# A change to a kernel

A Trainium2 kernel in raw Bass. Each change is traced through the code before it is run; then its result is given, and at the end why.

## The inputs

From the reference program:

~~~python
kernel_name = 'mk_adaln_d4_jaxref_r8_5d3a4a'
~~~

The reference program's inputs, by name, type and shape:

~~~text
L0_attn_x: float32 [1, 1024, 256]
L0_attn_Wq: float32 [1024, 256]
L0_attn_Wkv: float32 [2048, 256]
L0_attn_q_scale: float32 [128]
L0_attn_k_scale: float32 [128]
L0_attn_Wg: float32 [8, 256]
L0_attn_bg: float32 [8]
L0_attn_Wo: float32 [256, 1024]
L0_ffn_W_q: float32 [256, 128]
L0_ffn_keys: float32 [2, 64, 64]
L0_ffn_down_embed: float32 [512, 256]
L0_ffn_up_embed: float32 [512, 256]
L0_ffn_gate_w: float32 [256, 1024]
L0_ffn_up_w: float32 [256, 1024]
L0_ffn_down_w: float32 [1024, 256]
L0_c: float32 [1, 256]
L0_wmod: float32 [256, 1536]
L1_attn_Wq: float32 [256, 256]
L1_attn_bq: float32 [256]
L1_attn_Wk: float32 [256, 256]
L1_attn_bk: float32 [256]
L1_attn_Wv: float32 [256, 256]
L1_attn_bv: float32 [256]
L1_attn_Wbeta: float32 [256, 2]
L1_attn_bbeta: float32 [2]
L1_attn_Walpha: float32 [256, 2]
L1_attn_balpha: float32 [2]
L1_ffn_gate_weight: float32 [64, 256]
L1_ffn_gate_up_proj: float32 [64, 192, 256]
L1_ffn_down_proj: float32 [64, 256, 96]
L1_ffn_similarity: float32 [64, 64]
L1_c: float32 [1, 256]
L1_wmod: float32 [256, 1536]
L2_attn_Wq: float32 [256, 256]
L2_attn_Wk: float32 [256, 256]
L2_attn_Wv: float32 [256, 256]
L2_attn_Wo: float32 [256, 256]
L2_attn_conv_w: float32 [256, 1, 4]
L2_attn_conv_b: float32 [256]
L2_attn_Wig: float32 [256, 256]
L2_attn_big: float32 [256]
L2_attn_Wog: float32 [256, 256]
L2_attn_bog: float32 [256]
L2_attn_Wg: float32 [256, 16]
L2_attn_bg: float32 [16]
L2_attn_vnw: float32 [16]
L2_attn_vnb: float32 [16]
L2_attn_mnw: float32 [16]
L2_attn_mnb: float32 [16]
L2_attn_gnw: float32 [256]
L2_attn_gnb: float32 [256]
L2_attn_ln1w: float32 [256]
L2_attn_ln1b: float32 [256]
L2_attn_ln2w: float32 [256]
L2_attn_ln2b: float32 [256]
L2_attn_Wgate: float32 [256, 1024]
L2_attn_Wval: float32 [256, 1024]
L2_attn_Wout: float32 [1024, 256]
L2_ffn_gate_weight: float32 [8, 256]
L2_ffn_gate_w: float32 [8, 176, 256]
L2_ffn_up_w: float32 [8, 176, 256]
L2_ffn_down_w: float32 [8, 256, 176]
L2_ffn_sh_gate_w: float32 [352, 256]
L2_ffn_sh_up_w: float32 [352, 256]
L2_ffn_sh_down_w: float32 [256, 352]
L2_c: float32 [1, 256]
L2_wmod: float32 [256, 1536]
L3_attn_Wq: float32 [256, 2048]
L3_attn_Wk: float32 [256, 2048]
L3_attn_Wv: float32 [256, 2048]
L3_attn_Wo: float32 [2048, 256]
L3_attn_betas: float32 [1, 16, 1, 128]
L3_ffn_gate_w: float32 [8, 256]
L3_ffn_W: float32 [256, 256]
L3_ffn_atoms: float32 [64, 2048]
L3_ffn_expert_atom_weights: float32 [8, 64]
L3_ffn_importance: float32 [8, 2048]
L3_ffn_mask_idx: int32 [2048]
L3_c: float32 [1, 256]
L3_wmod: float32 [256, 1536]
~~~

## The kernel

This version passes the check below. Parts that the changes do not touch are left out, as marked.

~~~python
from contextlib import ExitStack, contextmanager
import numpy as np
import concourse.bass as bass
import concourse.mybir as mybir
F32 = mybir.dt.float32
F32R = mybir.dt.float32r
I32 = mybir.dt.int32
ACT = mybir.ActivationFunctionType
ALU = mybir.AluOpType
AX = mybir.AxisListType
P = 128
T = 1024
D = 256
DB = D // P
CH = 512
NCH = T // CH
TT = T // P
# ... lines 18 to 23 left out
    def link(self, eng, ins):
        ins.then_inc(self.sem, 1)
        self.k += 1
        if self.turn is None:
            self.done, self.k = self.done + 1, 0
            eng.wait_ge(self.sem, self.done)
        else:
            eng.wait_ge(self.sem, self.turn * self.each + (self.done + self.k))
# ... lines 32 to 36 left out
class Core:
    def __init__(self, nc, ctx, dram):
# ... lines 39 to 44 left out
        self.zeros = ctx.enter_context(nc.sbuf_tensor("zeros", [P, CH], F32))
        self.mean_w = ctx.enter_context(nc.sbuf_tensor("mean_w", [P, P], F32))
        self.eps = ctx.enter_context(nc.sbuf_tensor("eps", [P, 4], F32))
        self.bank = ctx.enter_context(nc.psum_tensor("bank", [P, 8, CH], F32))
        self.dve_chain = Chain(self.sem("dve_step"))
        self.act_chain = Chain(self.sem("act_step"))
        self.pool_chain = Chain(self.sem("pool_step"))
        self.calls = {}
    def sem(self, name):
        if self.local is None:
            return self.ctx.enter_context(self.nc.semaphore(name))
# ... lines 56 to 64 left out
    def idle_products(self, pe, count, bank=7):
# ... lines 66 to 76 left out
def chunk(c):
    return slice(c * CH, (c + 1) * CH)
def tile(t):
    return slice(t * P, (t + 1) * P)
# ... lines 81 to 97 left out
class Modulations:
# ... lines 99 to 113 left out
    def on_scalar(self, act, layers):
        for n in layers:
            act.wait_ge(self.w_in[n], 16)
            for b in range(DB):
                act.activation(self.w[n][:, b], self.w[n][:, b], ACT.Identity,
# ... lines 119 to 131 left out
    def finish(self, dve, layers, bank):
        k, step, first, count = self.k, self.k.dve_chain, layers[0], len(layers)
# ... lines 134 to 137 left out
        dve.sem_inc(self.copied, 1)
        for at in (SCALE_A, SCALE_B):
            s = mod[:, :, at:at + DB]
            step.link(dve, dve.tensor_scalar(s, s, 1.0, None, ALU.add))
        for at in (GATE_A, GATE_B):
# ... lines 143 to 173 left out
class LayerNorm:
    PIECES = 4
    W = T // PIECES
    def __init__(self, k, ctx, src, dst, scale, shift):
        self.k, self.src, self.dst, self.scale, self.shift = k, src, dst, scale, shift
        self.at = self.PIECES * k.calls.setdefault("layernorms", 0)
# ... lines 180 to 183 left out
        self.rs = ctx.enter_context(k.nc.sbuf_tensor(f"ln_rstd{self.at}", [P, T], F32))
    def piece(self, p):
        return slice(p * self.W, (p + 1) * self.W)
    def wait(self, eng, c=NCH - 1):
        for b in range(DB):
            eng.wait_ge(self.s[f"out_b{b}"], self.at + (c + 1) * self.PIECES // NCH)
    def on_tensor(self, pe):
        k, s = self.k, self.s
        for p in range(self.PIECES):
            for b in range(DB):
                last = pe.matmul(k.bank[:, p, 0:self.W], k.mean_w[:], self.src[:, b, self.piece(p)], start=(b == 0),
                                 stop=(b == DB - 1))
            last.then_inc(s["mean_ready"], 1)
        for p in range(self.PIECES):
            pe.wait_ge(s["squared"], self.at + p + 1)
            for b in range(DB):
                last = pe.matmul(k.bank[:, p, self.W:2 * self.W], k.mean_w[:], self.sq[:, b, self.piece(p)],
# ... lines 201 to 203 left out
    def on_vector(self, dve):
        k, s, dst = self.k, self.s, self.dst
        for p in range(self.PIECES):
            dve.wait_ge(s["mean_ready"], self.at + p + 1)
            dve.tensor_tensor(dst[:, :, self.piece(p)], self.src[:, :, self.piece(p)],
                              over(k.bank[:, p, 0:self.W], DB), ALU.subtract).then_inc(s["centered"], 1)
# ... lines 210 to 213 left out
        for p in range(self.PIECES):
            dve.wait_ge(s["root_ready"], self.at + p + 1)
            for b in (1, 0):
                dve.scalar_tensor_tensor(dst[:, b, self.piece(p)], dst[:, b, self.piece(p)], self.scale[:, b:b + 1],
                                         self.rs[:, self.piece(p)], ALU.mult, ALU.mult
# ... lines 219 to 222 left out
    def on_scalar(self, act):
        k, s, rs = self.k, self.s, self.rs
# ... lines 225 to 229 left out
        def shift_second(p):
            act.wait_ge(s["scaled_b1"], self.at + p + 1)
            act.activation(self.dst[:, 1, self.piece(p)], self.dst[:, 1, self.piece(p)], ACT.Identity,
                           bias=self.shift[:, 1:2]).then_inc(s["out_b1"], 1)
        for p in range(self.PIECES):
            act.wait_ge(s["var_ready"], self.at + p + 1)
            k.act_chain.link(act, act.activation(rs[:, self.piece(p)], k.bank[:, p, self.W:2 * self.W], ACT.Ln,
                                                 bias=k.eps[:, 0:1]))
            act.activation(rs[:, self.piece(p)], rs[:, self.piece(p)], ACT.Exp, scale=-0.5
# ... lines 239 to 258 left out
def gated_units(k, name, weights, units, gate, src=None, rows=None, turn=1, rows_per_turn=0, owner=None,
# ... lines 260 to 262 left out
    norm = route.norm if route else norm
    pairs = units // 2
    weighted = rows is not None
# ... lines 266 to 278 left out
    with ExitStack() as ctx:
        def sb(n, shape, dt=F32):
            return ctx.enter_context(nc.sbuf_tensor(f"{name}_{n}", shape, dt))
# ... lines 282 to 284 left out
        s = sb("s", [P, NCH, CH])
        a = sb("a", [P, NCH, CH])
        a_hi, a_lo = (sb("a_" + n, [P, NCH, CH], F32R) for n in ("hi", "lo"))
# ... lines 288 to 290 left out
        with nc.Block() as block:
            @block.sync
            def _(sp):
                def load_rows(dst, ready, g, j):
                    for p0, p1, r in owner(j):
                        sp.dma_start(dst[p0:p1], rows[bass.ds(g * rows_per_turn + r, 1)].to_broadcast(
# ... lines 297 to 329 left out
            def _(pool):
                def low_parts(u, half, out):
                    pool.wait_ge(in_hi_ready, u + 1)
                    pool.tensor_tensor(wi_lo[:, half], w[:, half, w_in_part], wi_hi[:, half].bitcast(F32),
                                       ALU.subtract).then_inc(in_split, 1)
                    pool.wait_ge(out_hi_ready, u + 1)
                    pool.tensor_tensor(wo_lo[:, out], w[:, half, w_out_part], wo_hi[:, out].bitcast(F32),
                                       ALU.subtract).then_inc(out_split, 1)
                if weighted:
                    route.on_pool(pool)
                for u in range(kept):
                    low_parts(u, u % 2, 2 + u)
                with pool.Fori(first_pair, pairs) as i:
                    for half in range(2):
                        low_parts(i * 2 + half, half, half)
            @block.tensor
            def _(pe):
# ... lines 347 to 353 left out
                def up(at, n, begin=False):
# ... lines 355 to 357 left out
                    if begin:
# ... lines 359 to 407 left out
            def _(act):
                def high_in(at, unit):
                    half = unit % 2
                    act.wait_ge(loaded[half], at * 32 + (32 + 32 * (unit // 2)))
                    act.activation(wi_hi[:, half], w[:, half, w_in_part], ACT.Identity).then_inc(in_hi_ready, 1)
                def high_out(at, unit, out):
                    half = unit % 2
                    act.wait_ge(loaded[half], at * 32 + (32 + 32 * (unit // 2)))
                    act.activation(wo_hi[:, out], w[:, half, w_out_part], ACT.Identity).then_inc(out_hi_ready, 1)
# ... lines 417 to 420 left out
                def high_act(at, n, values, first=False):
# ... lines 422 to 424 left out
                    act.activation(a_hi[:, n % 2, :], values, ACT.Identity).then_inc(hi_ready, 1)
# ... lines 426 to 434 left out
                if weighted:
                    route.on_scalar(act, -1)
                    for c in range(NCH):
                        norm.wait(act, c)
                        act.activation(src_hi[:, :, chunk(c)], src[:, :, chunk(c)], ACT.Identity
# ... lines 440 to 455 left out
                else:
# ... lines 457 to 459 left out
                    for c in range(NCH):
                        if norm:
                            norm.wait(act, c)
                        act.activation(src_hi[:, :, chunk(c)], src[:, :, chunk(c)], ACT.Identity
# ... lines 464 to 470 left out
            def _(dve):
# ... lines 472 to 491 left out
                def pair(i, first):
                    for n in range(4):
# ... lines 494 to 500 left out
                        else:
                            dve.sem_inc(gated, 1)
# ... lines 503 to 537 left out
def owners(f, count=2):
    def pieces(j):
        out, at = [], j * P
        while at < (j + 1) * P:
            end = min((at // f + 1) * f, (j + 1) * P)
            out.append((at - j * P, end - j * P, at // f))
            at = end
        if len(out) == 1:
            out = [(0, P // 2, out[0][2]), (P // 2, P, out[0][2])]
        assert len(out) == count
        return out
    return pieces
def l0_attention(k, norm):
    nc, d = k.nc, k.dram
# ... lines 552 to 564 stand in the diff
        def sb(n, shape, dt=F32):
            return ctx.enter_context(nc.sbuf_tensor("l0_" + n, shape, dt))
        wv = sb("wv", [P, DB, H * P])
        wv_hi, wv_lo = (sb("wv_" + n, [P, DB, H * P], F32R) for n in ("hi", "lo"))
        h_hi, h_lo = (sb("h_" + n, [P, DB, T], F32R) for n in ("hi", "lo"))
        w = sb("w", [P, 2, DB, 2 * P])
        w_hi, w_lo = (sb("w_" + n, [P, 2, DB, 2 * P], F32R) for n in ("hi", "lo"))
        wo = sb("wo", [P, H, D])
        wg = sb("wg", [P, DB, H])
# ... lines 574 to 579 stand in the diff
        rn = sb("rn", [P, 4, CH])
        mask = sb("mask", [P, TT, P])
# ... lines 582 to 588 stand in the diff
            def _(sp):
                sp.dma_start(w[:, 0], d["l0_wqk"][0].rearrange("(b p) n -> p b n", p=P)).then_inc(w_in[0], 16)
                sp.dma_start(wv[:], d["l0_wv"].rearrange("(b p) n -> p b n", p=P)).then_inc(s["v_w_in"], 16)
                sp.dma_start(wg[:], d["l0_wg"].rearrange("(b p) n -> p b n", p=P)).then_inc(s["v_w_in"], 16)
# ... lines 593 to 595 left out
                sp.dma_start(wo[:], d["l0_wo"].rearrange("(h p) n -> p h n", p=P)).then_inc(s["wo_in"], 16)
                for h in range(2, H):
                    sp.wait_ge(s["w_split"], h - 1)
# ... lines 599 to 601 left out
            def _(pool):
                step = k.pool_chain
                def low_parts(h):
                    pool.wait_ge(s["w_hi_ready"], h + 1)
                    pool.tensor_tensor(w_lo[:, h % 2], w[:, h % 2], w_hi[:, h % 2].bitcast(F32), ALU.subtract
                                       ).then_inc(s["w_split"], 1)
                step.link(pool, pool.memset(qk[:, :, 0:W], 0.0))
                step.link(pool, pool.memset(mask[:, TT - 1], 0.0))
                for rows, cols, sign in ((EVEN, EVEN, 1), (EVEN, ODD, -1), (ODD, EVEN, -1), (ODD, ODD, 1)):
                    part = mask[rows, TT - 1, cols]
                    step.link(pool, pool.affine_select(out=part, in_=part, compare_op=ALU.is_ge, fill=NEG, base=0,
                                                       pattern=[[-sign, W]], channel_multiplier=sign))
                step.link(pool, pool.tensor_copy(mask[:, 0:TT - 1], over(mask[:, TT - 1], TT - 1)))
                step.link(pool, pool.memset(mask[EVEN, 0, ODD], NEG))
                pool.sem_inc(s["mask_ready"], 1)
# ... lines 617 to 623 stand in the diff
                norm.on_tensor(pe)
                pe.wait_ge(s["v_w_in"], 48)
                for t in range(TT):
                    if t % (TT // NCH) == 0:
# ... lines 628 to 632 left out
                def project(n, h):
                    pe.wait_ge(s["w_split"], h + 1)
                    if h:
                        pe.wait_ge(s[side[n] + "_normed"], 2 * h)
                    for c in range(NCH):
                        if h == 0 and n == 0:
                            pe.wait_ge(s["h_split"], c + 1)
# ... lines 640 to 645 left out
                def values(t):
                    for n in range(2):
                        j = 2 * t + n
                        if j >= 2:
                            pe.wait_ge(s["v_copied"], j - 1)
# ... lines 651 to 656 left out
                def square_sums(n, h, banks):
                    for c in range(NCH):
                        pe.wait_ge(s[side[n] + "_squared"], 2 * h + c + 1)
                        pe.matmul(k.bank[:, banks[c], :], k.ones[:], sq[:, 2 * n + c, :], start=True, stop=True
                                  ).then_inc(s[side[n] + "_summed"], 1)
                def scores(h):
# ... lines 663 to 669 stand in the diff
                            width = cols.stop - cols.start
                            last = pe.matmul(out[rows, cols], qk[:, 0, at + rows.start:at + rows.stop],
# ... lines 672 to 693 stand in the diff
                    for t in range(4 * part, 4 * part + 4):
                        last = pe.transpose(k.bank[:, TURN[part], tile(t % 4)], sc[:, t, :], k.ident[:])
# ... lines 696 to 704 stand in the diff
                project(0, 0)
                project(1, 0)
                pe.wait_ge(s["wv_split"], 1)
                values(0)
                pe.wait_ge(s["gate_one"], 1)
                square_sums(0, 0, SUMS[0:2])
# ... lines 711 to 713 left out
                square_sums(1, 0, SUMS[0:2])
# ... lines 715 to 717 left out
                pe.wait_ge(s["v_copied"], 2 * TT)
                for h in range(H):
                    scores(h)
                    if h + 1 < H:
# ... lines 722 to 725 left out
                        square_sums(0, h + 1, SUMS[0:2])
                        pe.wait_ge(s["scores_read"], 2 * h + 2)
                        square_sums(1, h + 1, SUMS[2:4])
                    for c in range(NCH):
# ... lines 730 to 733 left out
                        else:
                            pe.wait_ge(s["pt_second_copied"], h)
                        if h:
                            mix_values(h - 1, c, MIX[c])
# ... lines 738 to 750 stand in the diff
                pe.wait_ge(s["wo_in"], 16)
                for m in range(DB):
                    project_out((H - 2,), m)
                for m in range(DB):
# ... lines 755 to 757 left out
            def _(act):
                step = k.act_chain
                def high_parts(h):
# ... lines 761 to 763 left out
                    act.activation(w_hi[:, h % 2], w[:, h % 2], ACT.Identity).then_inc(s["w_hi_ready"], 1)
                def values_copy(j):
                    act.wait_ge(s["v_ready"], j + 1)
                    act.activation(v[:, j // 2, chunk(j % 2)], k.bank[:, j % 2, :], ACT.Identity
                                   ).then_inc(s["v_copied"], 1)
# ... lines 769 to 775 left out
                    step.link(act, act.activation(both, both, ACT.Ln, scale=65536.0))
                    act.activation(both, both, ACT.Exp, scale=-0.5).then_inc(s[side[n] + "_root"], 1)
                def exponentials(h, part):
                    act.wait_ge(s["best_ready"], 2 * h + part + 1)
# ... lines 780 to 789 stand in the diff
                norm.on_scalar(act)
                act.preload_act_table_set(EXP_LN)
                for c in range(NCH):
                    norm.wait(act, c)
                    act.activation(h_hi[:, :, chunk(c)], k.h[:, :, chunk(c)], ACT.Identity
                                   ).then_inc(s["h_hi_ready"], 1)
# ... lines 796 to 814 left out
                for h in range(H):
# ... lines 816 to 818 left out
                    if h + 1 < H:
                        for c in range(NCH):
                            square(1, h + 1, c)
                    exponentials(h, 1)
# ... lines 823 to 833 stand in the diff
                    if h + 2 < H:
# ... lines 835 to 841 stand in the diff
                step = k.dve_chain
                for c in range(NCH):
                    dve.wait_ge(s["h_hi_ready"], c + 1)
                    dve.tensor_tensor(h_lo[:, :, chunk(c)], k.h[:, :, chunk(c)], h_hi[:, :, chunk(c)].bitcast(F32),
                                      ALU.subtract).then_inc(s["h_split"], 1)
# ... lines 847 to 858 left out
                def clamp(n, h, banks):
                    for c in range(NCH):
                        dve.wait_ge(s[side[n] + "_summed"], 2 * h + c + 1)
                        dve.tensor_scalar(rn[:, 2 * n + c, :], k.bank[:, banks[c], :], 1.0e-24, None, ALU.max
                                          ).then_inc(s[side[n] + "_clamped"], 1)
                def normalise(n, h):
                    dve.wait_ge(s[side[n] + "_root"], h + 1)
                    for c in range(NCH):
                        dve.scalar_tensor_tensor(qk[:, n, W + c * CH:W + (c + 1) * CH], k.bank[:, 4 + 2 * n + c, :],
                                                 scales[:, n:n + 1], rn[:, 2 * n + c, :], ALU.mult, ALU.mult
                                                 ).then_inc(s[side[n] + "_normed"], 1)
                def read_scores(h, part):
                    four = slice(4 * part, 4 * part + 4)
                    dve.wait_ge(s["scores_ready"], 2 * h + part + 1)
                    dve.tensor_tensor(sc[:, four], k.bank[:, SCORES[part], :].rearrange("p (t q) -> p t q", q=P),
# ... lines 874 to 878 left out
                def weigh(h, part):
                    four = slice(4 * part, 4 * part + 4)
                    dve.wait_ge(s["probs_exp"], TT * h + 4 * part + 4)
                    step.link(dve, dve.reciprocal(st[:, 3, four], st[:, 1, four]))
# ... lines 883 to 892 stand in the diff
                normalise(1, 0)
                for h in range(H):
                    for part in range(2):
                        read_scores(h, part)
                    if h + 1 < H:
                        clamp(0, h + 1, SUMS[0:2])
# ... lines 899 to 918 stand in the diff
                    last = dve.scalar_tensor_tensor(k.x[:, m, chunk(c)], k.bank[:, 4 + j, :],
                                                    k.mod[:, 0, GATE_A + m:GATE_A + m + 1], k.x[:, m, chunk(c)],
                                                    ALU.mult, ALU.add)
                last.then_inc(s["y_done"], 1)
def l0_ffn(k, norm, mods):
# ... lines 924 to 933 left out
    with ExitStack() as outer:
# ... lines 935 to 937 left out
        with ExitStack() as ctx:
            def sb(n, shape):
                return ctx.enter_context(nc.sbuf_tensor("l0f_" + n, shape, F32))
# ... lines 941 to 955 left out
            with nc.Block() as block:
# ... lines 957 to 1004 left out
                def _(act):
# ... lines 1006 to 1008 left out
                    act.activation(r[:].rearrange("p t g e -> p (t g e)"),
                                   k.bank[:, 2:4, :].rearrange("p b n -> p (b n)"), ACT.Identity
# ... lines 1011 to 1033 left out
                def _(dve):
# ... lines 1035 to 1069 left out
                    for t in range(TT):
# ... lines 1071 to 1076 left out
                        wv = w[:, t % 2, :]
                        step.link(dve, dve.scalar_tensor_tensor(wv, f[:, t % 2].rearrange("p i j -> p (i j)"),
                                                                best[:, t, TOP - 1:TOP], fe[:, t % 2, :],
                                                                ALU.is_ge, ALU.mult))
                        step.link(dve, dve.tensor_reduce(st[:, 3, t:t + 1], wv[:, 0:E - 1], AX.X, ALU.add))
                        dve.tensor_scalar(wv[:, E - 1:E], st[:, 3, t:t + 1], -1.0, 1.0, ALU.mult, ALU.add
# ... lines 1083 to 1091 left out
def l1_attention(k, norm):
    nc, d = k.nc, k.dram
    H = 2
    names = ("w_in", "z_ready", "z_abs_ready", "z_exp", "one_plus_ready", "z_ln", "gates_ready", "alpha_ready",
             "alpha_ln", "cla_ready", "qkv_ready", "qkv_biased", "k_squared", "k_sum_ready", "k_rn_ready", "k_normed",
             "la_tri_ready", "row_ready", "row_exp", "dt_ready", "dt_exp", "decay_ready", "to_end_ready", "to_end_exp",
             "kw_ready", "qk_turned", "qt_copied", "qg_ready", "st_ready", "attn_ready", "y_ready", "delta_ready",
             "state_ready", "x_added", "const_ready")
    s = {n: k.sem("l1_" + n) for n in names}
    with ExitStack() as ctx:
        def sb(n, shape):
            return ctx.enter_context(nc.sbuf_tensor("l1_" + n, shape, F32))
# ... lines 1104 to 1124 left out
        at = sb("at", [P, TT, H, P])
# ... lines 1126 to 1128 left out
        def banks(first):
# ... lines 1130 to 1132 left out
        with nc.Block() as block:
# ... lines 1134 to 1160 left out
            def _(pe):
# ... lines 1162 to 1220 left out
                for c in range(NCH):
# ... lines 1222 to 1230 left out
                    last.then_inc(s["y_ready"], 1)
                k.idle_products(pe, 1, 0)
            @block.scalar
            def _(act):
# ... lines 1235 to 1247 left out
                act.sem_inc(s["k_squared"], 1)
# ... lines 1249 to 1259 left out
                for t in range(TT):
                    act.wait_ge(s["qk_turned"], t + 1)
                    act.activation(qkt[:, t].rearrange("p a h q -> p (a h q)"), k.bank[:, t % 4, :], ACT.Identity
                                   ).then_inc(s["qt_copied"], 1)
            @block.vector
            def _(dve):
# ... lines 1266 to 1299 left out
                dve.tensor_tensor(te[:].rearrange("p t h -> p (t h)"), banks(4)[:, :, P - 1],
# ... lines 1301 to 1305 left out
                step.link(dve, dve.tensor_tensor(all_of(dt), banks(4), each(cla[:]), ALU.subtract))
# ... lines 1307 to 1325 left out
                dve.tensor_tensor(all_of(at), banks(4), all_of(dt), ALU.mult).then_inc(s["attn_ready"], 1)
                for c in range(NCH):
                    dve.wait_ge(s["y_ready"], c + 1)
# ... lines 1329 to 1333 left out
class SimilarRoute:
# ... lines 1335 to 1337 left out
    def __init__(self, k, ctx, norm):
        self.k, self.norm, E = k, norm, self.E
# ... lines 1340 to 1342 left out
        def sb(n, shape, dt=F32):
            return ctx.enter_context(k.nc.sbuf_tensor("l1f_" + n, shape, dt))
        self.rows = k.nc.dram_tensor("l1f_token_weights", (E, T), F32, kind="Internal").ap()
# ... lines 1346 to 1362 left out
    def on_sync(self, sp, part):
# ... lines 1364 to 1367 left out
        else:
            sp.wait_ge(s["eff_copied"], NCH)
            sp.dma_start(self.rows, self.eff[:]).then_inc(s["stored"], 16)
            sp.wait_ge(s["stored"], 16)
    def on_pool(self, pool):
        step, ready = self.k.pool_chain, self.s
# ... lines 1374 to 1377 left out
        step.link(pool, pool.affine_select(out=self.sim[m], in_=self.sim[m], compare_op=ALU.not_equal, fill=1.0, base=0,
                                           pattern=[[-1, self.E]], channel_multiplier=1))
        step.link(pool, pool.tensor_copy(self.mp[0:self.E], self.k.ident[0:self.E, 0:self.E]))
        pool.sem_inc(ready["sim_ready"], 1)
# ... lines 1382 to 1411 left out
    def on_scalar(self, act, at):
# ... lines 1413 to 1420 left out
        if at == 5:
            act.wait_ge(s["wt_ready"], 1)
            act.activation(self.wt[:], k.bank[:, self.WT:self.WT + 2, :].rearrange("p n q -> p (n q)"), ACT.Identity
                           ).then_inc(s["wt_copied"], 1)
        if at == 6:
            for c in range(NCH):
                act.wait_ge(s["eff_ready"], c + 1)
                act.activation(self.eff[:, chunk(c)], k.bank[0:E, self.EFF[c], :], ACT.Identity
# ... lines 1429 to 1431 left out
        step = k.dve_chain
# ... lines 1433 to 1483 left out
def l1_ffn(k, norm):
    d = k.dram
    with ExitStack() as ctx:
        weights = UnitWeights(k, ctx, "l1m", d["l1f_win"], d["l1f_wout"])
        route = SimilarRoute(k, ctx, norm)
        gated_units(k, "l1m", weights, route.E * 96 // P, gate_col(k, 1, GATE_B), rows=route.rows, turn=6,
                    rows_per_turn=8, owner=owners(96), route=route)
class HeadNorm:
    TILES = [(b, c) for b in range(DB) for c in range(NCH)]
    def __init__(self, k, ctx, name, buf, group, eps, var_bank, mean_bank=None, like=None):
        self.k, self.buf, self.group, self.eps = k, buf, group, eps
        self.var_bank, self.mean_bank = var_bank, mean_bank
        self.sq, self.rs = (like.sq, like.rs) if like else (
            ctx.enter_context(k.nc.sbuf_tensor(f"{name}_{n}", [P, DB, T], F32)) for n in ("square", "root"))
        self.mean_ready, self.centered, self.squared, self.var_ready, self.root_ready = (
            k.sem(f"{name}_{n}") for n in ("mean_ready", "centered", "squared", "var_ready", "root_ready"))
    def tile(self, m, n):
        b, c = self.TILES[n]
        return m[:, b, chunk(c)]
# ... lines 1503 to 1517 left out
    def root(self, act, n):
        act.wait_ge(self.var_ready, n + 1)
        r = self.tile(self.rs, n)
# ... lines 1521 to 1523 left out
def l2_attention(k, norm):
# ... lines 1525 to 1527 left out
    names = ("cols_in", "w_in", "wo_in", "pad_ready", "conv_ready", "silu_ready", "proj_ready",
             "proj_copied", "scanned", "mixed", "gated", "y_ready", "x_added", "w_hi_ready",
             "w_split", "h_hi_ready", "h_split", "xc_hi_ready", "xc_split")
    s = {n: k.sem("l2_" + n) for n in names}
    with ExitStack() as outer:
# ... lines 1533 to 1539 left out
        with ExitStack() as ctx:
            def sb(n, shape):
                return ctx.enter_context(nc.sbuf_tensor("l2_" + n, shape, F32))
            w = sb("w", [P, DB, PROJ * D])
            wo = sb("wo", [P, DB, D])
# ... lines 1545 to 1549 left out
            with nc.Block() as block:
                @block.sync
                def _(sp):
                    sp.dma_start(cols[:], d["l2_cols"]).then_inc(s["cols_in"], 16)
                    sp.dma_start(w[:], d["l2_w"].rearrange("(b p) n -> p b n", p=P)).then_inc(s["w_in"], 16)
                    sp.dma_start(wo[:], d["l2_wo"].rearrange("(b p) n -> p b n", p=P)).then_inc(s["wo_in"], 16)
# ... lines 1556 to 1578 left out
            with ExitStack() as inner:
                norm1 = LayerNorm(k, inner, k.h, hp[:, :, TAPS - 1:], col("ln1w"), col("ln1b"))
                with nc.Block() as block:
# ... lines 1582 to 1584 left out
                    def _(act):
                        act.wait_ge(s["w_in"], 16)
                        act.activation(w_hi[:], w[:], ACT.Identity).then_inc(s["w_hi_ready"], 1)
                        norm1.on_scalar(act)
                    @block.gpsimd
                    def _(pool):
                        pool.wait_ge(s["w_hi_ready"], 1)
                        pool.tensor_tensor(w_lo[:], w[:], w_hi[:].bitcast(F32), ALU.subtract
                                           ).then_inc(s["w_split"], 1)
            with nc.Block() as block:
                @block.tensor
                def _(pe):
                    pe.wait_ge(s["w_split"], 1)
                    for n in range(PROJ * 4):
# ... lines 1599 to 1606 left out
                        for q, (wq, xq, b) in enumerate(passes):
                            if n < NCH and q == 0:
                                pe.wait_ge(s["h_hi_ready"], n + 1)
                            if n < NCH and q == 2 * DB:
                                pe.wait_ge(s["h_split"], n + 1)
# ... lines 1612 to 1615 left out
                def _(dve):
                    step = k.dve_chain
                    for c in range(NCH):
                        dve.wait_ge(s["h_hi_ready"], c + 1)
                        dve.tensor_tensor(h_lo[:, :, chunk(c)], hp[:, :, TAPS - 1 + c * CH:TAPS - 1 + (c + 1) * CH],
                                          h_hi[:, :, chunk(c)].bitcast(F32), ALU.subtract).then_inc(s["h_split"], 1)
                    for b in range(DB):
# ... lines 1623 to 1629 left out
                        dve.sem_inc(s["conv_ready"], 1)
# ... lines 1631 to 1636 left out
                def _(act):
                    for c in range(NCH):
                        act.activation(h_hi[:, :, chunk(c)], hp[:, :, TAPS - 1 + c * CH:TAPS - 1 + (c + 1) * CH],
                                       ACT.Identity).then_inc(s["h_hi_ready"], 1)
                    act.preload_act_table(ACT.Silu)
                    for n in range(PROJ * 4):
# ... lines 1643 to 1649 left out
                        if j < IG:
                            act.activation(pr[:, j, m, chunk(c)], k.bank[:, n % 8, :], ACT.Identity
# ... lines 1652 to 1663 left out
            with nc.Block() as block:
                @block.tensor
                def _(pe):
# ... lines 1667 to 1687 left out
                    for n in range(4):
# ... lines 1689 to 1693 left out
                        last.then_inc(s["y_ready"], 1)
# ... lines 1695 to 1715 left out
                def _(dve):
# ... lines 1717 to 1734 left out
                    for b in range(DB):
# ... lines 1736 to 1740 left out
                        dve.sem_inc(s["scanned"], 1)
# ... lines 1742 to 1755 left out
                    for n in range(4):
                        c, m = n // 2, n % 2
                        dve.wait_ge(s["y_ready"], n + 1)
# ... lines 1759 to 1764 left out
class GroupRoute:
    E, GROUPS, F, UNITS, held = 8, 4, 176, 14, 8
    LOGITS, WT = 4, 5
    def __init__(self, k, ctx, norm):
        self.k, self.norm, E = k, norm, self.E
        names = ("w_in", "logits_ready", "shifted", "probs_exp", "weights_ready", "wt_ready", "wt_copied", "stored")
        self.s = {n: k.sem("l2f_" + n) for n in names}
        def sb(n, shape):
            return ctx.enter_context(k.nc.sbuf_tensor("l2f_" + n, shape, F32))
        self.rows = k.nc.dram_tensor("l2f_token_weights", (E + 1, T), F32, kind="Internal").ap()
# ... lines 1775 to 1781 left out
    def on_sync(self, sp, part):
# ... lines 1783 to 1785 left out
        else:
            sp.wait_ge(s["wt_copied"], 1)
            sp.dma_start(self.rows, self.wt[:]).then_inc(s["stored"], 16)
# ... lines 1789 to 1809 left out
    def on_scalar(self, act, at):
# ... lines 1811 to 1818 left out
        if at == 4:
            act.wait_ge(s["wt_ready"], 1)
            act.activation(self.wt[:], k.bank[0:E + 1, self.WT:self.WT + 2, :].rearrange("p n q -> p (n q)"),
                           ACT.Identity).then_inc(s["wt_copied"], 1)
    def on_vector(self, dve, at):
        k, s, E, GROUPS = self.k, self.s, self.E, self.GROUPS
        step = k.dve_chain
# ... lines 1826 to 1865 left out
def l3_attention(k, norm):
    nc, d = k.nc, k.dram
    H, HP, S = 16, 2, 64
# ... lines 1869 to 1873 left out
    EVEN, ODD = slice(0, S), slice(S, P)
    HALF = (EVEN, ODD)
    MEM, READ, Y, SCORES = 4, 6, 3, (5, 0)
# ... lines 1877 to 1886 left out
    with ExitStack() as ctx:
        def sb(n, shape, dt=F32):
            return ctx.enter_context(nc.sbuf_tensor("l3_" + n, shape, dt))
# ... lines 1890 to 1897 left out
        wo = sb("wo", [P, H, D])
# ... lines 1899 to 1911 left out
        pt = qk[:, :, 0, :].rearrange("p a (t q) -> p a t q", q=P)
# ... lines 1913 to 1917 left out
        with nc.Block() as block:
            @block.sync
            def _(sp):
# ... lines 1921 to 1925 left out
                sp.dma_start(wo[:], d["l3_wo"].rearrange("(j p) n -> p j n", p=P)).then_inc(s["wo_in"], 16)
# ... lines 1927 to 1930 left out
            def _(pool):
# ... lines 1932 to 1942 left out
                pool.sem_inc(s["const_ready"], 1)
# ... lines 1944 to 1947 left out
                pool.sem_inc(s["zeroed"], 1)
# ... lines 1949 to 1951 left out
            def _(pe):
                norm.on_tensor(pe)
                norm.wait(pe)
                def project_out(turn, begin, end):
# ... lines 1956 to 1961 left out
                    if end == Y_PARTS:
                        last.then_inc(s["y_ready"], 1)
# ... lines 1964 to 1976 left out
                def pair(i, first):
                    def projections(a, chunks):
                        for n in chunks:
                            if first and not a and n < NCH:
                                pe.wait_ge(s["h_split"], n + 1)
# ... lines 1982 to 2085 left out
                    pe.wait_ge(s["w_split"], i * DB + DB)
# ... lines 2087 to 2121 left out
            def _(act):
                norm.on_scalar(act)
                act.wait_ge(s["zeroed"], 1)
                def high_chunk(c):
                    act.activation(h_hi[:, :, chunk(c)], k.h[:, :, chunk(c)], ACT.Identity).then_inc(s["h_hi_ready"], 1)
                def high_part(i, b):
                    act.wait_ge(s["w_in"], i * 16 + 16)
                    act.activation(w_hi[:, b], w[:, b], ACT.Identity).then_inc(s["w_hi_ready"], 1)
                def pair(i, final):
# ... lines 2131 to 2138 left out
                    def values_copy(c):
                        at = V_BANKS[c]
                        act.wait_ge(s["v_ready"], i * 2 + (c + 1))
                        act.activation(v[EVEN, 4 * c:4 * c + 4, :, 0, :], k.bank[EVEN, at:at + 2, :].rearrange(
                            "p n (t a q) -> p (n t) a q", t=2, a=HP), ACT.Identity).then_inc(s["v_even_copied"], 1)
                    def keys_copy(a):
                        at = V_BANKS[a]
                        act.wait_ge(s["kt_ready"], i * HP + (a + 1))
                        act.activation(nkt[EVEN, a, :, 0, :], k.bank[EVEN, at:at + 2, :].rearrange(
                            "p n (t q) -> p (n t) q", q=P), ACT.Identity, scale=-1.0).then_inc(s["kt_even_copied"], 1)
# ... lines 2149 to 2159 left out
                    def probs_copy(a, c):
                        act.wait_ge(s["pt_ready"], i * 4 + (2 * a + c + 1))
                        act.activation(pt[:, a, 4 * c:4 * c + 4, :].rearrange("p t q -> p (t q)"), k.bank[:, c, :],
                                       ACT.Identity).then_inc(s["pt_copied"], 1)
                    def dot_scale(a):
                        act.wait_ge(s["dot_ready"], i * HP + (a + 1))
                        for o in range(2):
                            act.activation(att_by_half[:, a, o], k.bank[:, 2 + o, :].rearrange("p (t q) -> p t q", q=S),
                                           ACT.Identity, scale=bt[:, 1, a:a + 1]).then_inc(s["dot_scaled"], 1)
# ... lines 2169 to 2209 left out
            def _(dve):
# ... lines 2211 to 2214 left out
                def low_chunk(c):
                    dve.wait_ge(s["h_hi_ready"], c + 1)
                    dve.tensor_tensor(h_lo[:, :, chunk(c)], k.h[:, :, chunk(c)], h_hi[:, :, chunk(c)].bitcast(F32),
                                      ALU.subtract).then_inc(s["h_split"], 1)
                def low_part(i, b):
                    dve.wait_ge(s["w_hi_ready"], i * DB + (b + 1))
                    dve.tensor_tensor(w_lo[:, b], w[:, b], w_hi[:, b].bitcast(F32), ALU.subtract
                                      ).then_inc(s["w_split"], 1)
                def add_projection(turn):
                    dve.wait_ge(s["y_ready"], turn)
# ... lines 2225 to 2233 left out
                def add_reads(i, a, begin, end):
                    dve.wait_ge(s["turned"], i * 4 + ((3 if end == TT else 1) + a))
                    dve.wait_ge(s["dot_scaled"], i * 4 + 4)
                    for o in range(2):
                        rows = att_by_half[:, a, o, begin:end, :]
# ... lines 2239 to 2358 left out
def l3_ffn(k, norm):
# ... lines 2360 to 2371 left out
    with ExitStack() as ctx:
        def sb(n, shape, dt=F32):
            return ctx.enter_context(nc.sbuf_tensor("l3f_" + n, shape, dt))
# ... lines 2375 to 2401 left out
        with nc.Block() as block:
# ... lines 2403 to 2423 left out
            def _(pe):
# ... lines 2425 to 2458 left out
                pe.wait_ge(s["values_ready"], N // CH)
                pe.wait_ge(s["rt_split"], 1)
                pe.wait_ge(s["h_split"], NCH)
# ... lines 2462 to 2495 left out
            def _(act):
                norm.on_scalar(act)
                norm.wait(act)
                for c in range(NCH):
                    act.activation(h_hi[:, :, chunk(c)], k.h[:, :, chunk(c)], ACT.Identity
                                   ).then_inc(s["h_hi_ready"], 1)
# ... lines 2502 to 2517 left out
                for n in range(N // CH):
                    act.wait_ge(s["values_ready"], n + 1)
                    act.activation(val_all[:, chunk(n)], imp[:, chunk(n)], ACT.Identity).then_inc(s["val_hi_ready"], 1)
                def high(i, n, first=False):
# ... lines 2522 to 2524 left out
                    act.activation(a_hi[:, n % 2, :], a[:, n % 2, :], ACT.Identity).then_inc(s["hi_ready"], 1)
# ... lines 2526 to 2537 left out
            def _(dve):
# ... lines 2539 to 2548 left out
                for c in range(NCH):
                    dve.wait_ge(s["h_hi_ready"], c + 1)
                    dve.tensor_tensor(h_lo[:, :, chunk(c)], k.h[:, :, chunk(c)], h_hi[:, :, chunk(c)].bitcast(F32),
                                      ALU.subtract).then_inc(s["h_split"], 1)
# ... lines 2553 to 2584 left out
                dve.wait_ge(s["val_split"], N // CH)
# ... lines 2586 to 2660 left out
def laid_out(i):
# ... lines 2662 to 2709 left out
    two = [i["L2_attn_" + n] for n in ("ln1w", "ln1b", "ln2w", "ln2b", "vnw", "vnb", "mnw", "mnb", "gnw", "gnb",
                                       "conv_b")]
# ... lines 2712 to 2719 left out
    wi, wo = units(t(i["L2_ffn_gate_w"]), t(i["L2_ffn_up_w"]), t(i["L2_ffn_down_w"]))
# ... lines 2721 to 2744 left out
~~~

## The check

Each version is built for the chip and then run in the instruction-level simulator with its race detector on. The run must end, and the outputs must be finite and agree with the reference within bounds. A version can fail by a data race, a semaphore race, a deadlock, NaN or inf, wrong values, a read of memory that it has not written, or a refusal by the build. The simulator fills memory that was never written with NaN and refuses most reads of bytes that still belong to an earlier tile. The race detector takes semaphore waits and drains, with what follows from them, as order. Queue order serves between TensorE's matmuls and transposes, except in the row-tile case below; on another engine it does not order a compute instruction's write after an earlier compute instruction's read, whatever the distance. It also counts as data races, when nothing orders them, two engines on one PSUM bank and 32-partition quadrant, reads included; two matmuls from different row tiles of one tiling mode into one bank and quadrant; and two Pool instructions in which different Q7 cores both read or both write the same 16 partitions, the cores being counted from each operand's start partition. A wait on an engine's compute instruction covers its earlier compute instructions. Most reads of SBUF or PSUM bytes last written under another tensor's name are refused, padding included.

## Change 1, to the kernel above

~~~diff
--- before.py
+++ after.py
@@ -552,13 +552,13 @@
     H, W = 8, 64
     SCALE = 8.0
     EVEN, ODD = slice(0, W), slice(W, P)
-    SCORES, SUMS, MIX, TURN = (0, 1), (2, 3, 0, 1), ((2, 3), (0, 1)), (2, 3)
+    SCORES, SUMS, MIX, TURN = (0, 1), (2, 3, 0, 1), (2, 0), (2, 3)
     names = ("v_w_in", "v_ready", "v_copied", "g_ready", "gate_one", "gate_exp", "gates_ready", "mask_ready",
              "qscale_in", "wo_in", "q_ready", "k_ready", "q_squared", "k_squared", "q_summed", "k_summed",
              "q_clamped", "k_clamped", "q_root", "k_root", "q_normed", "k_normed", "scores_ready", "scores_read",
              "best_ready", "probs_exp", "probs_ready", "turned", "pt_first_copied", "pt_second_copied", "o_ready",
-             "o_even_copied", "o_added", "y_ready", "y_done", "h_hi_ready", "h_split", "wv_hi_ready", "wv_split", "w_hi_ready",
-             "w_split")
+             "o_copied", "y_ready", "y_done", "h_hi_ready", "h_split", "wv_hi_ready", "wv_split", "w_hi_ready",
+             "w_split", "v_moved")
     s = {n: k.sem("l0_" + n) for n in names}
     w_in = [k.sem(f"l0_w_in{n}") for n in range(2)]
     with ExitStack() as ctx:
@@ -574,6 +574,7 @@
         bg = sb("bg", [P, H])
         scales = sb("scales", [P, 2])
         v = sb("v", [P, TT, H * P])
+        v_before = sb("v_before", [P, TT, H * P])
         gates = sb("gates", [P, TT, H])
         qk = sb("qk", [P, 2, W + T])
         sq = norm.sq[:].rearrange("p b (c q) -> p (b c) q", q=CH)
@@ -582,7 +583,8 @@
         sc = sb("sc", [P, TT, P])
         st = sb("st", [P, 4, TT])
         pt = sb("pt", [P, TT, P])
-        o = sb("o", [P, H, T])
+        o_own = sb("o", [P, H - 3, T])
+        o = [o_own[:, h] for h in range(H - 3)] + [wv[:, 0], wv[:, 1], norm.rs[:]]
         side = ("q", "k")
         with nc.Block() as block:
             @block.sync
@@ -617,7 +619,16 @@
                 low_parts(0)
                 pool.wait_ge(s["wv_hi_ready"], 1)
                 pool.tensor_tensor(wv_lo[:], wv[:], wv_hi[:].bitcast(F32), ALU.subtract).then_inc(s["wv_split"], 1)
-                for h in range(1, H):
+                low_parts(1)
+                pool.wait_ge(s["w_split"], 2)
+                step.link(pool, pool.memset(v_before[ODD, 0, :], 0.0))
+                for t in range(TT):
+                    pool.wait_ge(s["v_copied"], 2 * t + 2)
+                    step.link(pool, pool.tensor_copy(v_before[EVEN, t, :], v[EVEN, t, :]))
+                    if t + 1 < TT:
+                        step.link(pool, pool.tensor_copy(v_before[ODD, t + 1, :], v[ODD, t, :]))
+                pool.sem_inc(s["v_moved"], 1)
+                for h in range(2, H):
                     low_parts(h)
             @block.tensor
             def _(pe):
@@ -663,7 +674,7 @@
                     for n in range(2):
                         pe.wait_ge(s[side[n] + "_normed"], 2 * h + 2)
                     if h >= 2:
-                        pe.wait_ge(s["o_added"], 2 * h - 2)
+                        pe.wait_ge(s["o_copied"], 2 * h - 2)
                     for t in range(TT):
                         at, out = W + t * P, k.bank[:, SCORES[t // 4], (t % 4) * P:(t % 4 + 1) * P]
                         for rows, cols, key in ((EVEN, EVEN, at), (ODD, slice(0, P), at), (EVEN, ODD, at - W)):
@@ -672,22 +683,15 @@
                                              qk[:, 1, key:key + width], start=True, stop=True)
                         if t % 4 == 3:
                             last.then_inc(s["scores_ready"], 1)
-                def mix_values(h, c, banks):
+                def mix_values(h, c, bank):
                     by = slice(h * P, (h + 1) * P)
-                    rows = pt[:].rearrange("p t q -> p (t q)")
-                    even, odd = (k.bank[:, n, :] for n in banks)
                     pe.wait_ge(s["pt_second_copied" if c else "pt_first_copied"], h + 1)
-                    first = 4 * c * P
-                    before = max(4 * c - 1, 0)
-                    for n in range(4):
-                        t = 4 * c + n
-                        pe.matmul(even[:, tile(n)], v[EVEN, t, by], rows[EVEN, tile(t)], start=True, stop=True)
-                        if n == 0:
-                            pe.matmul(odd[:, 0:W], v[ODD, before, by], rows[ODD, first:first + W], start=True,
-                                      stop=True)
-                        begin, end = n * P + W, min((n + 1) * P + W, CH)
-                        last = pe.matmul(odd[:, begin:end], v[ODD, t, by], rows[ODD, first + begin:first + end],
-                                         start=True, stop=True)
+                    if h == 0:
+                        pe.wait_ge(s["v_moved"], 1)
+                    for t in range(4 * c, 4 * c + 4):
+                        out = k.bank[:, bank, tile(t % 4)]
+                        pe.matmul(out[:, EVEN], v_before[:, t, by], pt[:, t, EVEN], start=True, stop=True)
+                        last = pe.matmul(out[:, ODD], v[:, t, by], pt[:, t, ODD], start=True, stop=True)
                     last.then_inc(s["o_ready"], 1)
                 def turn_probs(h, part):
                     pe.wait_ge(s["probs_ready"], 2 * h + part + 1)
@@ -696,9 +700,9 @@
                     last.then_inc(s["turned"], 1)
                 def project_out(heads, m):
                     for h in heads:
-                        pe.wait_ge(s["o_added"], 2 * h + 2)
+                        pe.wait_ge(s["o_copied"], 2 * h + 2)
                         for c in range(NCH):
-                            last = pe.matmul(k.bank[:, 4 + 2 * m + c, :], wo[:, h, tile(m)], o[:, h, chunk(c)],
+                            last = pe.matmul(k.bank[:, 4 + 2 * m + c, :], wo[:, h, tile(m)], o[h][:, chunk(c)],
                                              start=(h == 0), stop=(h == H - 1), skip_group_check=True)
                             if h == H - 1:
                                 last.then_inc(s["y_ready"], 1)
@@ -738,13 +742,13 @@
                     if h == H - 1:
                         project_out(range(H - 2), 0)
                     if h:
-                        pe.wait_ge(s["o_added"], 2 * h - 1)
+                        pe.wait_ge(s["o_copied"], 2 * h - 1)
                     turn_probs(h, 0)
                     if h + 2 < H:
                         project(0, h + 2)
                     turn_probs(h, 1)
                 project_out(range(H - 2), 1)
-                pe.wait_ge(s["o_added"], 2 * H - 2)
+                pe.wait_ge(s["o_copied"], 2 * H - 2)
                 pe.wait_ge(s["pt_second_copied"], H)
                 for c in range(NCH):
                     mix_values(H - 1, c, MIX[c])
@@ -780,10 +784,9 @@
                     for t in range(4 * part, 4 * part + 4):
                         act.activation(sc[:, t, :], sc[:, t, :], ACT.Exp, bias=st[:, 0, t:t + 1],
                                        accum_out=st[:, 1, t:t + 1]).then_inc(s["probs_exp"], 1)
-                def even_copy(h, c):
+                def mixed_copy(h, c):
                     act.wait_ge(s["o_ready"], 2 * h + c + 1)
-                    act.activation(o[:, h, chunk(c)], k.bank[:, MIX[c][0], :], ACT.Identity
-                                   ).then_inc(s["o_even_copied"], 1)
+                    act.activation(o[h][:, chunk(c)], k.bank[:, MIX[c], :], ACT.Identity).then_inc(s["o_copied"], 1)
                 high_parts(0)
                 act.wait_ge(s["v_w_in"], 48)
                 act.activation(wv_hi[:], wv[:], ACT.Identity).then_inc(s["wv_hi_ready"], 1)
@@ -823,11 +826,11 @@
                     if h + 1 < H:
                         root(0, h + 1)
                     if h:
-                        even_copy(h - 1, 0)
+                        mixed_copy(h - 1, 0)
                     if h + 1 < H:
                         root(1, h + 1)
                     if h:
-                        even_copy(h - 1, 1)
+                        mixed_copy(h - 1, 1)
                     act.wait_ge(s["turned"], 2 * h + 1)
                     act.activation(pt[:, 0:4, :].rearrange("p t q -> p (t q)"), k.bank[:, TURN[0], :], ACT.Identity
                                    ).then_inc(s["pt_first_copied"], 1)
@@ -835,7 +838,7 @@
                         for c in range(NCH):
                             square(0, h + 2, c)
                 for c in range(NCH):
-                    even_copy(H - 1, c)
+                    mixed_copy(H - 1, c)
             @block.vector
             def _(dve):
                 norm.on_vector(dve)
@@ -883,10 +886,6 @@
                     step.link(dve, dve.tensor_tensor(st[:, 3, four], st[:, 3, four], gates[:, four, h], ALU.mult))
                     dve.tensor_tensor(sc[:, four], sc[:, four], over(st[:, 3, four], P, 2), ALU.mult
                                       ).then_inc(s["probs_ready"], 1)
-                def add_sides(h, c):
-                    dve.wait_ge(s["o_even_copied"], 2 * h + c + 1)
-                    dve.tensor_tensor(o[:, h, chunk(c)], o[:, h, chunk(c)], k.bank[:, MIX[c][1], :], ALU.add
-                                      ).then_inc(s["o_added"], 1)
                 clamp(0, 0, SUMS[0:2])
                 clamp(1, 0, SUMS[0:2])
                 normalise(0, 0)
@@ -899,20 +898,14 @@
                     weigh(h, 0)
                     if h + 1 < H:
                         clamp(1, h + 1, SUMS[2:4])
-                    if h:
-                        add_sides(h - 1, 0)
                     if h + 1 < H:
                         normalise(0, h + 1)
                     weigh(h, 1)
                     if h + 1 < H:
                         normalise(1, h + 1)
-                    if h:
-                        add_sides(h - 1, 1)
                     dve.wait_ge(s["turned"], 2 * h + 2)
                     dve.tensor_copy(pt[:, 4:8, :].rearrange("p t q -> p (t q)"), k.bank[:, TURN[1], :]
                                     ).then_inc(s["pt_second_copied"], 1)
-                for c in range(NCH):
-                    add_sides(H - 1, c)
                 for j in range(4):
                     m, c = j // 2, j % 2
                     dve.wait_ge(s["y_ready"], j + 1)
~~~

### Trace

**Step 1. Hunks in order.**
- `MIX` becomes `(2, 0)`, one PSUM bank per chunk. `o_even_copied` and `o_added` give way to `o_copied` and `v_moved`.
- New SBUF tensor `v_before`, `[P, 8, 1024]` fp32.
- `o` becomes a list: five slices of `o_own`, then `wv[:, 0]`, `wv[:, 1]`, `norm.rs[:]`.
- Pool: `low_parts(1)`, a wait on `w_split`, a memset and copies from `v` into `v_before`, then `v_moved`.
- `scores` waits on `o_copied`.
- `mix_values`: two full-partition matmuls per tile into one bank, and a wait on `v_moved` at h = 0.
- `project_out` and the head loop wait on `o_copied` and read `o[h]`.
- ScalarE `mixed_copy` replaces `even_copy`.
- VectorE `add_sides` and its calls are removed.

**Step 2. Space.** `v_before` adds 8 × 1024 × 4 = 32768 bytes per partition. `o` shrinks from 32768 to 20480. The net growth is 20480 bytes. The outer allocations are left out, so the total cannot be formed. The reuse of `wv` and `norm.rs` returns 12288 bytes.

**Step 3. Arithmetic.** `scores` puts EVEN rows against EVEN keys in block (EVEN, EVEN), and EVEN rows against the keys at `at - W` in block (EVEN, ODD). ODD rows get both halves of their own tile. After the transpose, `pt[:, t, EVEN]` has the tile's EVEN keys on partitions 0–63 and the previous tile's ODD keys on 64–127.

`v_before[EVEN, t] = v[EVEN, t]` and `v_before[ODD, t + 1] = v[ODD, t]` match that layout. For t = 0 the ODD half is zeros, under `mask[EVEN, 0, ODD] = NEG`. For t = 7, `v_before[ODD, 7]` comes from trip 6. ODD queries use `v[:, t]`. All of `v_before` is written. Each matmul is `[128,128]ᵀ × [128,64]` into 64 columns with start and stop, so nothing accumulates across them. The values agree with the old even-plus-odd sum.

**Step 4. Pool chain.** Trip t waits `v_copied >= 2t + 2`: 2, then 4, ending at 16. That is `values_copy(j)` for j = 2t and 2t + 1, both chunks of `v[:, t]`. Each copy goes through `step.link`, which increments and then waits, so each of them completes before the next Pool instruction.

`low_parts(1)` is not linked, but `pool.wait_ge(s["w_split"], 2)` follows it before the memset on `ODD`. That wait covers `low_parts(0)` and the `wv_lo` subtraction too. This matters, because an operand starting at partition 64 maps Q7 cores differently from one starting at 0. `sem_inc(v_moved)` and `low_parts(2)` both come after the last link's wait. The Pool conflict rule is therefore met.

**Step 5. Deadlock?** `low_parts(2)` now sits behind `v_copied >= 16`. TensorE first needs `w_split >= 3` in `project(0, 2)`, inside the head loop, after its own `pe.wait_ge(s["v_copied"], 2 * TT)`. The values path needs `wv_split`, which is posted before the new code. `low_parts(1)` needs `w_hi_ready >= 2`, as before. Lines 796–814, which place `high_parts(1)`, are left out. If `high_parts(1)` came late, Pool would only be delayed, since the `values_copy` calls do not wait on Pool's later work.

`o_copied` counts 2h + c + 1 after `mixed_copy(h, c)`, as `o_added` did. It now depends on a shorter chain.

**Step 6. `wv` as `o[5]`, `o[6]`.** `wv[:, b]` is `[P, 1024]`, equal to `[P, T]`. Its printed readers are ScalarE's `wv_hi` copy and Pool's subtraction. Pool waits on `wv_hi_ready` and increments `wv_split`. TensorE waits on `wv_split` before `values(0)`, and later posts `o_ready` 11, which `mixed_copy(5, 0)` waits on. Both reads are ordered before the write. The bytes are written and read under the name `l0_wv`.

**Step 7. `norm.rs` as `o[7]`.** It is `[P, T]`. VectorE reads it in `norm.on_vector`, and ScalarE's Exp reads and writes it. The later VectorE `h_split` increment covers VectorE's reads. ScalarE's `h_hi_ready` covers the Exp and feeds `h_split`. TensorE waits on `h_split` in `project(0, 0)`, far before `o_ready` 15. `sq` aliases `norm.sq`, a different tensor. This closes under the same name.

**Step 8. Bank 2.** The chunk-0 mix of head h−1 writes bank 2, which the old code also wrote here as `even`. Its guards in lines 730–733 are left out and unchanged. `mixed_copy(h−1, 0)` reads bank 2. `turn_probs(h, 0)` overwrites it after `o_copied >= 2h − 1`, which is that copy: 1 for h = 1, 13 for h = 7. The final mix at c = 0 waits `pt_first_copied >= 8`, ScalarE's read of bank 2.

**Step 9. Bank 3.** The old `o_added >= 2h − 1` also covered VectorE's read of bank 3 in `add_sides`. The mix no longer writes bank 3 and that read is gone. `turn_probs(h, 1)` still needs two earlier VectorE reads of bank 3 finished: `clamp(0, h+1)` and the `pt[:, 4:8]` copy of head h−1.

It waits `probs_ready >= 2h + 2` from `weigh(h, 1)`. VectorE issues that after both reads, and the check counts a wait on an engine's compute instruction as covering its earlier compute instructions. `turn_probs(h, 0)` waits on `weigh(h, 0)`, which follows `clamp(0, h+1)` on bank 2. No needed order left with `add_sides`.

**Step 10. Bank 0.** `mixed_copy(h−1, 1)` reads bank 0 and brings `o_copied` to 2h. The next writer is `scores(h+1)`, which waits 2(h+1) − 2 = 2h: 2 for `scores(2)`, 12 for `scores(7)`. `scores(1)` follows no mix. The final mix at c = 1 follows `o_copied >= 14`, the copy of head 6, chunk 1.

VectorE's `clamp(1, h+1)` on banks 0 and 1 against the c = 1 mix is the old pairing, with guards in the omitted lines. Bank 1 loses one writer and one reader. `scores(h+1)` on bank 1 is ordered after `clamp(1, h+1)` through `k_normed >= 2h + 4`.

**Step 11. Removed VectorE waits.** `add_sides` made VectorE wait on `o_even_copied`. The VectorE work after it has its own waits: `normalise` on `_root`, `weigh` on `probs_exp`, the `pt` copy on `turned`, and the tail on `y_ready`.

The `pt[:, 4:8]` overwrite for head h waits `turned >= 2h + 2`. That TensorE increment comes after `mix_values(h−1, 1)`, so it covers those reads. ScalarE's overwrite of `pt[:, 0:4]` waits on `turned >= 2h + 1` likewise. The next `read_scores` on bank 0 waits on `scores_ready`, which follows `o_copied`.

**Step 12. Row tiles.** The new matmuls take 128-partition operands, with no row tiling. `project_out` waits 2h + 2 per head, ending at 16, which the final two copies reach.

**Step 13. Weighing.** No fault follows from the printed lines. The riskiest new access is TensorE's read of `v_before`, closed by `pe.wait_ge(s["v_moved"], 1)` after the linked copies. The Pool memset beside `low_parts(1)` is closed by the `w_split >= 2` wait. The remaining doubts are the 20 KiB of growth against an unknown total and the omitted guards. The version should pass.

Verdict before the run: it passes the check (chance of passing: 80 in 100).

### Result

The version passed the check. It also gave the right result on a Trainium2 chip.

## Why change 1 passed

A near version failed with a data race:

~~~text
RaceCondition: Serialization hazard (Pool instruction with Q7 core 4 writing SBUF partitions 64-79 then Pool instruction with Q7 core 0 writing SBUF partitions 64-79): the earlier instruction is Pool instruction #26 and engine Pool is only synchronized with Pool instructions through #25 when the current instruction issues; two Q7 cores both reading, or both writing, the same 16 SBUF partitions at the same time can corrupt data and hang the Pool engine (seen on trn2 hardware). Make the Pool engine wait for the earlier instruction's completion before it issues the current one.
Earlier instruction:
[cut]
~~~

From that version to this one:

~~~diff
--- before.py
+++ after.py
@@ -621,4 +621,5 @@
                 pool.tensor_tensor(wv_lo[:], wv[:], wv_hi[:].bitcast(F32), ALU.subtract).then_inc(s["wv_split"], 1)
                 low_parts(1)
+                pool.wait_ge(s["w_split"], 2)
                 step.link(pool, pool.memset(v_before[ODD, 0, :], 0.0))
                 for t in range(TT):
~~~

The weakest place is the new Pool memset `pool.memset(v_before[ODD, 0, :], 0.0)`, which starts at partition 64. Just before it stand three unlinked 128-partition subtractions: `low_parts(0)`, the `wv_lo` one and `low_parts(1)`.

The deciding rule comes from the check and its message: two different Q7 cores must not both write the same 16 partitions unordered, cores being counted from each operand's start partition. A full-partition subtraction gives partitions 64-79 to core 4; the memset gives them to core 0. Different tensors do not help.

`pool.wait_ge(s["w_split"], 2)` closes this. The count 2 arrives when `low_parts(1)` completes, and the check lets that wait cover Pool's earlier instructions. Without the line, the near version reports core 4, then core 0, on partitions 64-79. The message is cut, so #26 is likely one of those three subtractions and the later instruction likely the memset. Before the change, only full-partition subtractions followed them, with the same cores on the same partitions.

The Trainium skill's "GPSIMD Engine Reference" agrees that consecutive Pool instructions are no barrier between cores. The near version on a chip: not run.

The trace in hindsight. Step 4 decided it: it saw that an operand starting at partition 64 maps cores differently and named the `w_split` wait as the closing line. Step 13 ranked that place second, behind the read of `v_before`; the near run failed at the memset's wait. 

Step 2 could not form the total; the build settles that the 20480 added bytes fit. Step 5 guessed that a late `high_parts(1)` would only delay Pool; the run ended, so no deadlock arose. Steps 8 and 10 rested on left-out guards for banks 2, 0 and 1; the race detector reported nothing there.

To carry over. When a change adds a Pool instruction whose operand starts at a partition other than 0, check that a semaphore wait or an explicit drain orders it after every unlinked Pool instruction before it where different Q7 cores both read or both write the same 16 partitions, even on other tensors.
